# Reordered batch-norm statistics chain between the two passes (TensorE and VectorE), with renumbered semaphores

A Trainium2 kernel in raw Bass, reviewed for correctness before it was run.

## The reference

~~~python
import numpy as np
import jax
import jax.numpy as jnp
def _softmax(x, axis=-1):
    return jax.nn.softmax(x, axis=axis)
def _gelu(x):
    return jax.nn.gelu(x, approximate=True)
def _silu(x):
    return jax.nn.silu(x)
def _sigmoid(x):
    return jax.nn.sigmoid(x)
def _layernorm(x, axis=-1, eps=1e-5):
    m = jnp.mean(x, axis=axis, keepdims=True)
    v = jnp.var(x, axis=axis, keepdims=True)
    return (x - m) / jnp.sqrt(v + eps)
def _scatter_add(tgt, idx, src, axis=0):
    return tgt.at[idx].add(src)
def _segment_sum(src, seg, n):
    return jax.ops.segment_sum(src, seg, n)
kernel_name = 'mk_conv_preact_d1_conv_nhwc512_f4847f'
def setup_inputs(seed: int = 0):
    np.random.seed(seed)
    _w = jnp.asarray
    def _rec_inputs():
        import jax
        import jax.numpy as jnp
        _gk = jax.random.key(seed)
        x = -0.000125 + 0.9999 * jax.random.normal(jax.random.fold_in(_gk, 1), (16, 64, 64, 512), jnp.float32)
        return x
    x = _rec_inputs()
    def _L0_conv_setup():
        import jax, jax.numpy as jnp
        import numpy as np
        B, H, W, C, K = (16, 64, 64, 512, 128)
        EPS_L1 = 1e-09
        EPS_BN = 1e-05
        LEAK = 0.2
        key = jax.random.key(seed)
        ks = jax.random.split(key, 4)
        x = jax.random.normal(ks[0], (B, H, W, C), dtype=jnp.float32)
        Wq = jax.random.normal(ks[1], (C, C), dtype=jnp.float32) * (1.0 / np.sqrt(C))
        Mk = jax.random.normal(ks[2], (K, C), dtype=jnp.float32) * (1.0 / np.sqrt(C))
        Mv = jax.random.normal(ks[3], (C, K), dtype=jnp.float32) * (1.0 / np.sqrt(K))
        return {'x': x, 'Wq': Wq, 'bq': jnp.zeros((C,), jnp.float32), 'Mk': Mk, 'Mv': Mv, 'bv': jnp.zeros((C,), jnp.float32), 'gamma': jnp.ones((C,), jnp.float32), 'beta': jnp.zeros((C,), jnp.float32)}
    _L0_conv_all = _L0_conv_setup()
    _L0_conv_in = {k: v for k, v in _L0_conv_all.items() if k in ('Wq', 'bq', 'Mk', 'Mv', 'bv', 'gamma', 'beta', )}
    del _L0_conv_all
    return {
        "x": x,
        "L0_conv_Wq": _L0_conv_in["Wq"],
        "L0_conv_bq": _L0_conv_in["bq"],
        "L0_conv_Mk": _L0_conv_in["Mk"],
        "L0_conv_Mv": _L0_conv_in["Mv"],
        "L0_conv_bv": _L0_conv_in["bv"],
        "L0_conv_gamma": _L0_conv_in["gamma"],
        "L0_conv_beta": _L0_conv_in["beta"],
    }
def reference(x, L0_conv_Wq, L0_conv_bq, L0_conv_Mk, L0_conv_Mv, L0_conv_bv, L0_conv_gamma, L0_conv_beta):
    import jax
    import jax.numpy as jnp
    def _L0_conv_ref(x, Wq, bq, Mk, Mv, bv, gamma, beta):
        import jax, jax.numpy as jnp
        import numpy as np
        B, H, W, C, K = (16, 64, 64, 512, 128)
        EPS_L1 = 1e-09
        EPS_BN = 1e-05
        LEAK = 0.2
        b, h, w, c = x.shape
        idn = x
        q = jnp.einsum('bhwc,dc->bhwd', x, Wq) + bq
        qn = q.reshape(b, h * w, c)
        attn = jnp.einsum('bnc,kc->bnk', qn, Mk)
        attn = jax.nn.softmax(attn, axis=1)
        attn = attn / (EPS_L1 + attn.sum(axis=2, keepdims=True))
        out = jnp.einsum('bnk,ck->bnc', attn, Mv) + bv
        mean = out.mean(axis=(0, 1))
        var = out.var(axis=(0, 1))
        out = (out - mean) * jax.lax.rsqrt(var + EPS_BN) * gamma + beta
        out = out.reshape(b, h, w, c) + idn
        return jnp.where(out > 0, out, LEAK * out)
    def _gn(v, G=32, eps=1e-5):
        B_, H_, W_, C_ = v.shape
        g = v.reshape(B_, H_, W_, G, C_ // G)
        m = jnp.mean(g, axis=(1, 2, 4), keepdims=True)
        s = jnp.var(g, axis=(1, 2, 4), keepdims=True)
        return ((g - m) / jnp.sqrt(s + eps)).reshape(v.shape)
    def _ln_c(v, eps=1e-6):
        m = jnp.mean(v, axis=-1, keepdims=True)
        s = jnp.var(v, axis=-1, keepdims=True)
        return (v - m) / jnp.sqrt(s + eps)
    def _ln_t(v, eps=1e-5):
        m = jnp.mean(v, axis=-1, keepdims=True)
        s = jnp.var(v, axis=-1, keepdims=True)
        return (v - m) / jnp.sqrt(s + eps)
    def _to_tokens(v):
        B_, H_, W_, C_ = v.shape
        return v.reshape(B_, H_ * W_, C_)
    def _from_tokens(t, like):
        return t.reshape(like.shape)
    x = x + _L0_conv_ref(_gn(x), L0_conv_Wq, L0_conv_bq, L0_conv_Mk, L0_conv_Mv, L0_conv_bv, L0_conv_gamma, L0_conv_beta)
    return x
_drawn_inputs = setup_inputs
def setup_inputs(seed=0):
    import zlib
    import numpy as np
    out = dict(_drawn_inputs(seed))
    spreads = {'L0_conv_bq': (0.0, 0.1),
     'L0_conv_bv': (0.0, 0.1),
     'L0_conv_gamma': (1.0, 0.2),
     'L0_conv_beta': (0.0, 0.1)}
    factors = {}
    for name, (base, spread) in spreads.items():
        noise = np.random.default_rng([zlib.crc32(name.encode()), seed]).standard_normal(out[name].shape)
        drawn = base * np.exp(spread * noise) if base else spread * noise
        out[name] = jnp.asarray(drawn.astype(out[name].dtype))
    for name, factor in factors.items():
        out[name] = (out[name] * factor).astype(out[name].dtype)
    return out
~~~

## The kernel before

This version passed the check below.

Parts that the change does not touch are left out, as marked.

~~~python
from contextlib import ExitStack
import concourse.bass as bass
from concourse import mybir
P = 128
F32 = mybir.dt.float32
F32R = mybir.dt.float32r
ALU = mybir.AluOpType
ACT = mybir.ActivationFunctionType
AX = mybir.AxisListType
EPS_GN = 1e-5
EPS_L1 = 1e-9
EPS_BN = 1e-5
LEAK = 0.2
GROUPS = 32
LAG_XSPLIT = 8
LAG_LOGITS = 10
LAG_EXP = 18
LAG_PROBS = 20
LAG_TURN = 21
LAG_SPLIT = 22
LAG_SPILL = 24
LAG_GRAM = 23
ATTN_SLOTS = 3
LAG_LOAD = -1
XSPLIT = 2
STAGE = 3
SOFT = 12
ROT = 3
DRAIN = 16
UNROLL1 = 24
UNROLL2 = 24
X_SLOTS = 12
# ... lines 33 to 35 left out
def gated_attention_kernel(nc, x, Wq, bq, Mk, Mv, bv, gamma, beta, out):
    B, H, W_, C = x.shape
    K = Mk.shape[0]
    CH = C // P
    TOK = H * W_
    ST = 4 * P
    SB = TOK // ST
    NS = B * SB
    NTOK = B * TOK
    GC = C // GROUPS
# ... lines 46 to 48 left out
    attn_dram = nc.dram_tensor("attn_spill", [NS, P, 4 * K], F32, kind="Internal").ap()
    with ExitStack() as ctx:
        def sb(name, shape, dt=F32):
            return ctx.enter_context(nc.sbuf_tensor(name, shape, dt))
        def sem(name):
            return ctx.enter_context(nc.semaphore(name))
# ... lines 55 to 57 left out
        attn_hl = sb("attn_hl", [P, 2, 4, 2, K], F32R)
        attn_acc = sb("attn_acc", [P, 4 * K])
        AT = sb("AT", [P, CH, K])
        ATs = sb("ATs", [P, ROT, CH, K])
        MvT = sb("MvT", [P, C])
        ident = sb("ident", [P, P])
        ones = sb("ones", [P, P])
        gavg = sb("gavg", [P, P])
        vecs = sb("vecs", [16, P])
        vcol = sb("vcol", [P, 4, CH])
        half_neg = sb("half_neg", [P, CH])
        bnst = sb("bnst", [P, ROT, CH, SB, 6])
# ... lines 70 to 91 left out
        tinv = sb("tinv", [P, 4])
        mrow = sb("mrow", [1, K])
        mcol = sb("mcol", [P, 1])
        omean = sb("omean", [P, CH])
        bn_s = sb("bn_s", [P, CH])
        bn_d = sb("bn_d", [P, CH])
        bn_m = sb("bn_m", [P, CH])
        bn_t = sb("bn_t", [P, CH])
        gstd = sb("gstd", [P, B, CH])
        coef = sb("coef", [P, B, CH])
        Tcol = sb("Tcol", [P, B, CH])
        cur = sb("cur", [P, 3, 3, CH])
        with ExitStack() as first:
            def sb1(name, shape, dt=F32):
                return first.enter_context(nc.sbuf_tensor(name, shape, dt))
# ... lines 107 to 117 left out
        zs = stage[:, 0:2, :].rearrange("p s (c n) -> p s c n", c=CH)
        prod = stage[:, 2, 0:C]
        gram, gram_hl, gram_hh, gram_half, cov = (stage[:, 2, C + i * K:C + (i + 1) * K] for i in range(5))
        MvS0 = ring[:, 9, 0:C].rearrange("p (c k) -> p c k", c=CH)
        WqS = ring[:, 10, :].rearrange("p (d c) -> p d c", d=CH)
        MkS = ring[:, 11, 0:C]
        MkT = ring[:, 11, 2 * C:3 * C].rearrange("p (d k) -> p d k", d=CH)
        ps = ctx.enter_context(nc.psum_tensor("ps", [P, 8, 512], F32))
        xtb = ps[:, 0:4, :]
        logit_b = ps[:, 4, :]
        turn_b = ps[:, 5, :]
        gram_b = ps[:, 6, 0:2 * K]
        misc = ps[:, 7, :]
        q_b = ps[:, 0:3, :]
        back_b = ps[:, 3:7, :]
# ... lines 133 to 179 left out
        attn_spilled = [sem(f"attn_spilled{i}") for i in range(ATTN_SLOTS)]
        gram_parts = sem("gram_parts")
        gram_turned = sem("gram_turned")
        bn_psum = sem("bn_psum")
        bn_sbuf = sem("bn_sbuf")
        bn_self = sem("bn_self")
        bn_guess = sem("bn_guess")
        x2_loaded = [sem(f"x2_loaded{i}") for i in range(X_SLOTS)]
# ... lines 188 to 205 left out
        def since(k, j, lag, unroll=UNROLL1):
            n = unroll * k + j - lag
            return None if isinstance(n, int) and n < 0 else n
        def drained(k, j, lag):
            return isinstance(k, int) and NS - DRAIN <= UNROLL1 * k + j - lag < NS
        def probs_on_act(k, j):
            return (j - LAG_EXP) % SB >= 3 or drained(k, j, LAG_PROBS)
        def turn_bank(k, j):
            free = isinstance(k, int) and UNROLL1 * k + j >= NS + 2
            return ps[:, 0, :] if free and j % 2 else turn_b
        def pass1(eng, step):
            last = NS // UNROLL1
# ... lines 218 to 287 left out
        def _(pool):
            pool.memset(ident[:, :], 0.0).then_inc(ident_zeroed, 1)
            pool.memset(gavg[:, :], 1.0 / GC).then_inc(ident_zeroed, 1)
            pool.memset(ones[:, :], 1.0).then_inc(consts_ready, 1)
            pool.memset(half_neg[:, :], -0.5).then_inc(consts_ready, 1)
            pool.wait_ge(ident_zeroed, 2)
            pool.affine_select(out=ident[:, :], in_=ident[:, :], compare_op=ALU.not_equal, fill=1.0, base=0,
                               pattern=[[-1, P]], channel_multiplier=1).then_inc(consts_ready, 1)
            gv = gavg[:, :].rearrange("p (g c) -> p g c", c=GC)
# ... lines 297 to 299 left out
            pool.affine_select(out=gv, in_=gv, compare_op=ALU.is_ge, fill=0.0, base=GC - 1,
                               pattern=[[GC, P // GC], [0, GC]], channel_multiplier=-1).then_inc(consts_ready, 1)
            pool.memset(attn_acc[:, :], 0.0).then_inc(acc_zeroed, 1)
            pool.wait_ge(acc_zeroed, 1)
            def step(k, j):
# ... lines 305 to 307 left out
                if in_range(k, j, LAG_XSPLIT):
                    n, q = since(k, j, LAG_XSPLIT), (j - LAG_XSPLIT) % X_SLOTS
                    pool.wait_ge(x_hi_ready, n + 1)
                    pool.tensor_tensor(x_hl[:, q % 3, 1, :, :].rearrange("p c n -> p (c n)"), ring[:, q, 0:XSPLIT * ST],
                                       x_hl[:, q % 3, 0, :, :].rearrange("p c n -> p (c n)"), ALU.subtract)\
                        .then_inc(x_lo_ready, 1)
                if in_range(k, j, LAG_PROBS) and not probs_on_act(k, j):
                    pool.wait_ge(einv_ready, batch(k, j, LAG_PROBS) + 1)
                    pool.wait_ge(probs_ready, since(k, j, LAG_PROBS))
                if in_range(k, j, LAG_SPLIT):
                    n, q = since(k, j, LAG_SPLIT), (j - LAG_SPLIT) % ATTN_SLOTS
                    def add():
                        if not isinstance(k, int) or n >= 1:
                            pool.wait_ge(attn_added, n)
                        pool.tensor_tensor(attn_acc[:, :], attn_acc[:, :], attn[:, q, :], ALU.add).then_inc(attn_added, 1)
                    def split():
                        pool.wait_ge(attn_hi_ready, n + 1)
                        pool.tensor_tensor(attn_hl[:, (j - LAG_SPLIT) % 2, :, 1, :], attn[:, q, :].rearrange("p (t k) -> p t k", t=4),
                                           attn_hl[:, (j - LAG_SPLIT) % 2, :, 0, :], ALU.subtract).then_inc(attn_lo_ready, 1)
                    pool.wait_ge(attn_ready, n + 1)
                    if not drained(k, j, LAG_SPLIT):
                        add()
                        split()
                    elif j % 2:
                        add()
                    else:
                        pool.wait_ge(attn_lo_ready, n)
                        split()
                        add()
                if in_range(k, j, LAG_PROBS) and not probs_on_act(k, j):
                    q = (j - LAG_PROBS) % SOFT
                    b2 = ((j - LAG_PROBS) // SB) % ROT
                    pool.tensor_scalar(soft[:, q, :], soft[:, q, :], einv[:, b2:b2 + 1], 1.0, ALU.mult,
                                       ALU.mult).then_inc(probs_ready, 1)
            pass1(pool, step)
            pool.wait_ge(bn_sbuf, 5)
            pool.tensor_tensor(guess[:, :], var_e[:, :], half_neg[:, :], ALU.pow).then_inc(bn_guess, 1)
        @block.tensor
        def _(pe):
            pe.wait_ge(consts_ready, 4)
            def setup1():
                pe.wait_ge(mk_loaded, 16)
                for d in range(CH):
                    mm = pe.transpose(misc[:, d * P:(d + 1) * P], MkS[:, d * P:(d + 1) * P], ident[:, :])
                mm.then_inc(setup_psum, 1)
                pe.wait_ge(mv_loaded, 16)
                for c in range(CH):
                    mm = pe.transpose(logit_b[:, c * P:(c + 1) * P], MvS0[:, c, :], ident[:, :])
                mm.then_inc(setup_psum, 1)
                pe.wait_ge(vecs_loaded, 64)
                pe.transpose(turn_b[:, 0:16], vecs[:, :], ident[0:16, 0:16]).then_inc(setup_psum, 1)
            def setup2():
                pe.wait_ge(wq_loaded, 16)
                pe.wait_ge(setup_sbuf, 3)
                for c in range(CH):
                    for d in range(CH):
                        mm = pe.matmul(misc[:, c * K:(c + 1) * K], WqS[:, d, c * P:(c + 1) * P], MkT[:, d, :],
                                       start=(d == 0), stop=(d == CH - 1))
                mm.then_inc(setup_psum, 1)
                for d in range(CH):
                    mm = pe.matmul(turn_b[:, 16:17], MkT[:, d, :], vcol[:, 0, d:d + 1], start=(d == 0), stop=(d == CH - 1))
                mm.then_inc(setup_psum, 1)
            def step(k, j):
                if isinstance(k, int) and UNROLL1 * k + j == 3:
# ... lines 372 to 376 left out
                s = since(k, j, 0)
                if in_range(k, j, 0):
                    pe.wait_ge(x_loaded[j % STAGE], 16 * (UNROLL1 // STAGE * k + j // STAGE + 1))
                    for h in range(2):
                        if not isinstance(k, int) or s >= 1:
                            pe.wait_ge(xt_copied, 2 * s + h - 1)
                        for c in (2 * h, 2 * h + 1):
                            for t in range(4):
                                mm = pe.transpose(xtb[:, c, t * P:(t + 1) * P], xs[:, j % STAGE, t, c * P:(c + 1) * P],
                                                  ident[:, :])
                        mm.then_inc(xt_ready, 1)
                if j % SB == 1 and in_range(k, j, SB + 1):
                    pe.wait_ge(spread_ready, batch(k, j, SB + 1) + 1)
                    pe.matmul(misc[:, 8:8 + CH], gavg[:, :], spread[:, :], start=True, stop=True).then_inc(gvar_ready, 1)
                if j % SB == 2 and in_range(k, j, SB + 2):
                    pe.wait_ge(shift_ready, batch(k, j, SB + 2) + 1)
                    par = ((j - SB - 2) // SB) % ROT
                    for c in range(CH):
                        mm = pe.matmul(misc[:, 16:17], AT[:, c, :], shift_cur[:, par, c:c + 1], start=(c == 0), stop=(c == CH - 1))
                    mm.then_inc(lshift_ready, 1)
                if in_range(k, j, LAG_LOGITS):
                    n, q = since(k, j, LAG_LOGITS), (j - LAG_LOGITS) % X_SLOTS
                    par = ((j - LAG_LOGITS) // SB) % ROT
                    if (j - LAG_LOGITS) % SB == 0:
                        pe.wait_ge(weights_ready, batch(k, j, LAG_LOGITS) + 1)
                    if not isinstance(k, int) or n >= 1:
                        pe.wait_ge(logits_copied, n)
                    for c in range(XSPLIT, CH):
                        pe.matmul(logit_b, ATs[:, par, c, :], ring[:, q, c * ST:(c + 1) * ST],
                                  start=(c == XSPLIT), stop=False, skip_group_check=True)
                    pe.wait_ge(x_lo_ready, n + 1)
                    for c in range(XSPLIT):
                        for w, v in ((0, 0), (0, 1), (1, 0)):
                            mm = pe.matmul(logit_b, A_hl[:, par, w, c, :], x_hl[:, q % 3, v, c, :], start=False,
                                           stop=(c == XSPLIT - 1 and w == 1), skip_group_check=True)
                    mm.then_inc(logits_ready, 1)
                if in_range(k, j, LAG_TURN):
                    n, q = since(k, j, LAG_TURN), (j - LAG_TURN) % SOFT
                    pe.wait_ge(probs_ready, n + 1)
                    if isinstance(k, int) and s == NS + 3:
                        pe.wait_ge(xt_copied, 2 * NS)
                    elif isinstance(k, int) and s > NS + 3:
                        pe.wait_ge(attn_ready, n - 1)
                    elif not isinstance(k, int) or n >= 1:
                        pe.wait_ge(attn_ready, n)
                    for t in range(4):
                        mm = pe.transpose(turn_bank(k, j)[:, t * P:(t + 1) * P], soft[:, q, t * P:(t + 1) * P], ident[:, :])
                    mm.then_inc(turned, 1)
                if in_range(k, j, LAG_GRAM):
                    n, q = since(k, j, LAG_GRAM), (j - LAG_GRAM) % 2
                    pe.wait_ge(attn_lo_ready, n + 1)
                    for t in range(4):
                        mm = pe.matmul(gram_b, attn_hl[:, q, t, 0, :], attn_hl[:, q, t, :, :],
                                       start=(isinstance(k, int) and n == 0 and t == 0),
                                       stop=(isinstance(k, int) and n == NS - 1 and t == 3), skip_group_check=True)
                    mm.then_inc(gram_done, 1)
                if j % SB == 0 and in_range(k, j, SB):
                    pe.wait_ge(chan_ready, batch(k, j, SB) + 1)
                    pe.matmul(misc[:, 0:CH], gavg[:, :], chan[:, :, 0], start=True, stop=True).then_inc(gmean_ready, 1)
            pass1(pe, step)
            pe.wait_ge(attn_added, NS)
            for t in range(4):
                pe.matmul(misc[0:1, 0:K], ones[:, 0:1], attn_acc[:, t * K:(t + 1) * K], start=(t == 0), stop=(t == 3))
            for t in range(4):
                mm = pe.matmul(misc[:, K:K + 1], attn_acc[:, t * K:(t + 1) * K], ones[:, 0:1], start=(t == 0), stop=(t == 3))
            mm.then_inc(bn_psum, 1)
            pe.wait_ge(gram_parts, 1)
            pe.transpose(turn_b[:, 0:K], gram_hl, ident[:, :]).then_inc(gram_turned, 1)
            pe.wait_ge(bn_sbuf, 2)
            pe.matmul(misc[:, 2 * K:3 * K], mrow[:, :], mrow[:, :], start=True, stop=True).then_inc(bn_psum, 1)
            pe.wait_ge(bn_sbuf, 3)
            pe.matmul(turn_b, cov, MvT[:, :], start=True, stop=True).then_inc(bn_psum, 1)
            pe.wait_ge(bn_sbuf, 4)
            for c in range(CH):
                pe.matmul(misc[:, 3 * K + c:3 * K + c + 1], prod[:, c * P:(c + 1) * P], ones[:, 0:1], start=True, stop=True)
            for c in range(CH):
                mm = pe.matmul(misc[:, 3 * K + 8 + c:3 * K + 9 + c], MvT[:, c * P:(c + 1) * P], mcol[:, :], start=True, stop=True)
            mm.then_inc(bn_psum, 1)
            def weights(b):
                pe.wait_ge(MvS_ready, b + 1)
                for c in range(CH):
                    mm = pe.transpose(turn2_b[:, c * P:(c + 1) * P], MvS[:, c, :], ident[:, :])
                mm.then_inc(Wout_psum, 1)
            def turn_attn(k, j):
                i = UNROLL2 * k + j
                pe.wait_ge(attn2_loaded[j % A2_SLOTS], 16 * (3 * k + j // A2_SLOTS + 1))
                if j % SB == 5 and (not isinstance(k, int) or i - 2 + SB < NS):
                    pe.wait_ge(Wout_lo_ready, 3 * k + j // SB + 2)
                elif not isinstance(i, int) or i >= 1:
                    pe.wait_ge(attnT_lo_ready, i)
                for t in range(4):
                    mm = pe.transpose(turn2_b[:, t * P:(t + 1) * P], attn2[:, j % A2_SLOTS, t * K:(t + 1) * K], ident[:, :])
                mm.then_inc(attnT_ready, 1)
            weights(0)
            pe.wait_ge(Wout_lo_ready, 1)
            turn_attn(0, 0)
            def turn_back(k, j, h):
                i = UNROLL2 * k + j
                if h == 0:
                    pe.wait_ge(leaky_done, 2 * i + 2)
                if not isinstance(i, int) or i >= 1:
                    pe.wait_ge(y_ready, 2 * i - 1 + h)
                for t in (2 * h, 2 * h + 1):
                    for c in range(CH):
                        mm = pe.transpose(back_b[:, t, c * P:(c + 1) * P], zs[:, j % 2, c, t * P:(t + 1) * P], ident[:, :])
                mm.then_inc(turned_back, 1)
            def step2(k, j):
                i = UNROLL2 * k + j
                static = isinstance(k, int)
                if not static or i + 1 < NS:
                    turn_attn(k, j + 1)
                pe.wait_ge(x2_loaded[j % X_SLOTS], 16 * (2 * k + j // X_SLOTS + 1))
                if j % SB == 0:
                    pe.wait_ge(Wout_lo_ready, 3 * k + j // SB + 1)
                for c in range(CH):
                    m = 4 * j + c
                    if not static or 4 * i + c >= 3:
                        pe.wait_ge(z_ready, 4 * i + c - 2)
                    for t in range(4):
                        xt = ring[:, j % X_SLOTS, t * C + c * P:t * C + (c + 1) * P]
                        pe.matmul(q_b[:, m % 3, t * P:(t + 1) * P], xt, ident[:, :], is_transpose=True,
                                  start=(t == 0), stop=False, skip_group_check=True)
                    if c == 0:
                        pe.wait_ge(attnT_lo_ready, i + 1)
                    W_hi, W_lo = (W[:, j // SB, c * P:(c + 1) * P] for W in (Wout_hi, Wout_lo))
                    pe.matmul(q_b[:, m % 3, :], W_hi, attnT_hi[:, j % 2, :], start=False, stop=False, skip_group_check=True)
                    pe.matmul(q_b[:, m % 3, :], W_hi, attnT_lo[:, j % 2, :], start=False, stop=False, skip_group_check=True)
                    pe.matmul(q_b[:, m % 3, :], W_lo, attnT_hi[:, j % 2, :], start=False, stop=True, skip_group_check=True)\
                      .then_inc(q_filled, 1)
                    if c % 2 and (not static or i >= 1):
                        turn_back(k, j - 1, c // 2)
                    if c == 1 and j % SB == 3 and (not static or i + SB < NS):
                        pe.wait_ge(attnT_lo_ready, i + 2)
                        weights(3 * k + j // SB + 1)
            pass2(pe, step2)
            last = NS - 1
            for h in range(2):
# ... lines 514 to 583 left out
        def _(dve):
            dve.wait_ge(consts_ready, 4)
            def setup1():
                dve.wait_ge(setup_psum, 1)
                dve.tensor_copy(ring[:, 11, 2 * C:3 * C], misc).then_inc(setup_sbuf, 1)
                dve.wait_ge(setup_psum, 2)
                dve.tensor_copy(MvT[:, :], logit_b).then_inc(setup_sbuf, 1)
                dve.wait_ge(setup_psum, 3)
                dve.tensor_copy(vcol[:, :, :].rearrange("p v c -> p (v c)"), turn_b[:, 0:16]).then_inc(setup_sbuf, 1)
            def setup2():
                dve.wait_ge(setup_psum, 4)
                dve.tensor_copy(AT[:, :, :].rearrange("p c k -> p (c k)"), misc).then_inc(setup_sbuf, 1)
                dve.wait_ge(setup_psum, 5)
                dve.tensor_copy(bias0[:, :], turn_b[:, 16:17]).then_inc(setup_sbuf, 1)
                dve.wait_ge(setup_sbuf, 5)
            def newton(n, done):
                dve.tensor_tensor(nw1[:, :], guess[:, :], guess[:, :], ALU.mult).then_inc(nw1_ready, 1)
                dve.wait_ge(nw1_ready, n)
                dve.tensor_tensor(nw2[:, :], nw1[:, :], var_e[:, :], ALU.mult).then_inc(nw2_ready, 1)
                dve.wait_ge(nw2_ready, n)
                dve.tensor_scalar(nw3[:, :], nw2[:, :], -0.5, 1.5, ALU.mult, ALU.add).then_inc(nw3_ready, 1)
                dve.wait_ge(nw3_ready, n)
                dve.tensor_tensor(done, guess[:, :], nw3[:, :], ALU.mult).then_inc(rstd_ready, 1)
                dve.wait_ge(rstd_ready, n)
            def step(k, j):
# ... lines 609 to 622 left out
                def variance():
                    if j % SB == 1 and in_range(k, j, SB + 1):
                        dve.wait_ge(gvar_ready, batch(k, j, SB + 1) + 1)
                        dve.tensor_scalar(var_e[:, :], misc[:, 8:8 + CH], EPS_GN, None, ALU.add).then_inc(var_e_ready, 1)
                if in_range(k, j, 0):
                    for h in range(2):
# ... lines 629 to 640 left out
                if j % SB == 1 and in_range(k, j, SB + 1):
# ... lines 642 to 644 left out
                    newton(b + 1, rstd_cur[:, par, :])
                    dve.tensor_tensor(shift_cur[:, par, :], misc[:, 0:CH], rstd_cur[:, par, :], ALU.mult)\
                       .then_inc(shift_ready, 1)
                    dve.tensor_tensor(ATs[:, par, :, :], AT[:, :, :],
                                      rstd_cur[:, par, :].unsqueeze(2).to_broadcast([P, CH, K]),
                                      ALU.mult).then_inc(weights_scaled, 1)
                    dve.wait_ge(weights_scaled, b + 1)
                    dve.tensor_copy(A_hl[:, par, 0, :, :], ATs[:, par, 0:XSPLIT, :]).then_inc(weights_hi, 1)
                    dve.wait_ge(weights_hi, b + 1)
                    dve.tensor_tensor(A_hl[:, par, 1, :, :], ATs[:, par, 0:XSPLIT, :], A_hl[:, par, 0, :, :],
                                      ALU.subtract).then_inc(weights_ready, 1)
                    dve.wait_ge(shift_ready, b + 1)
                    dve.tensor_copy(rstd[:, bass.ds(b, 1), :], rstd_cur[:, par:par + 1, :])
                    dve.tensor_tensor(gstd[:, bass.ds(b, 1), :], var_e[:, :].unsqueeze(1), rstd_cur[:, par:par + 1, :],
                                      ALU.mult)
                    dve.tensor_copy(shift[:, bass.ds(b, 1), :], shift_cur[:, par:par + 1, :]).then_inc(cols_kept, 1)
                if j % SB == 2 and in_range(k, j, SB + 2):
                    b1, par1 = batch(k, j, SB + 2), ((j - SB - 2) // SB) % ROT
                    dve.wait_ge(lshift_ready, b1 + 1)
                    dve.tensor_tensor(lbias[:, par1:par1 + 1], bias0[:, :], misc[:, 16:17], ALU.subtract)\
                       .then_inc(lbias_ready, 1)
                if (j - LAG_PROBS) % SB == 0 and in_range(k, j, LAG_PROBS):
                    bp, parp = batch(k, j, LAG_PROBS), ((j - LAG_PROBS) // SB) % ROT
                    dve.wait_ge(exp_ready, SB * (bp + 1))
                    dve.tensor_reduce(esum1[:, parp:parp + 1], esum[:, parp, :], AX.X, ALU.add).then_inc(esum_ready, 1)
                    dve.wait_ge(esum_ready, bp + 1)
                    dve.reciprocal(einv[:, parp:parp + 1], esum1[:, parp:parp + 1]).then_inc(einv_ready, 1)
                if in_range(k, j, LAG_LOGITS):
                    n, q = since(k, j, LAG_LOGITS), (j - LAG_LOGITS) % SOFT
                    g, parl = (j - LAG_LOGITS) % SB, ((j - LAG_LOGITS) // SB) % ROT
                    bl = batch(k, j, LAG_LOGITS)
                    dve.wait_ge(lbias_ready, bl + 1)
                    dve.wait_ge(logits_ready, n + 1)
                    if not static or n >= SOFT:
                        dve.wait_ge(turned, n - SOFT + 1)
                    dve.tensor_scalar(soft[:, q, :], logit_b, lbias[:, parl:parl + 1], None, ALU.add, ALU.max,
                                      accum_out=smax[:, parl, g:g + 1]).then_inc(logits_copied, 1)
                    if g == SB - 1:
                        dve.wait_ge(logits_copied, n + 1)
                        dve.tensor_reduce(nmax[:, parl:parl + 1], smax[:, parl, :], AX.X, ALU.max, negate=True)\
                           .then_inc(nmax_ready, 1)
                if in_range(k, j, LAG_TURN):
                    n, q = since(k, j, LAG_TURN), (j - LAG_TURN) % ATTN_SLOTS
                    tb = turn_bank(k, j).rearrange("p (t k) -> p t k", t=4)
                    dve.wait_ge(turned, n + 1)
                    dve.tensor_reduce(tsum[:, :], tb, AX.X, ALU.add).then_inc(tsum_ready, 1)
                    dve.wait_ge(tsum_ready, n + 1)
                    dve.tensor_scalar(tsum_e[:, :], tsum[:, :], EPS_L1, None, ALU.add).then_inc(tsum_e_ready, 1)
                    dve.wait_ge(tsum_e_ready, n + 1)
                    dve.reciprocal(tinv[:, :], tsum_e[:, :]).then_inc(tinv_ready, 1)
                    dve.wait_ge(tinv_ready, n + 1)
                    if not static or n >= ATTN_SLOTS:
                        dve.wait_ge(attn_spilled[q], 16 * (UNROLL1 // ATTN_SLOTS * k + (j - LAG_TURN) // ATTN_SLOTS))
                        dve.wait_ge(attn_added, n - ATTN_SLOTS + 1)
                        dve.wait_ge(attn_lo_ready, n - ATTN_SLOTS + 1)
                    dve.tensor_tensor(attn[:, q, :].rearrange("p (t k) -> p t k", t=4), tb,
                                      tinv[:, :].unsqueeze(2).to_broadcast([P, 4, K]), ALU.mult).then_inc(attn_ready, 1)
                if complete:
                    b = batch(k, j, SB)
                    dve.wait_ge(gmean_ready, b + 1)
                    dve.tensor_tensor(dev[:, :], chan[:, :, 0], misc[:, 0:CH], ALU.subtract).then_inc(dev_ready, 1)
                    dve.wait_ge(dev_ready, b + 1)
                    dve.tensor_tensor(dev2[:, :], dev[:, :], dev[:, :], ALU.mult).then_inc(dev2_ready, 1)
                    dve.wait_ge(dev2_ready, b + 1)
                    dve.tensor_tensor(spread[:, :], dev2[:, :], chan[:, :, 1], ALU.add).then_inc(spread_ready, 1)
                if drained(k, j, LAG_SPLIT) and j % 2:
                    n, q = since(k, j, LAG_SPLIT), (j - LAG_SPLIT) % ATTN_SLOTS
                    dve.wait_ge(attn_lo_ready, n)
                    dve.wait_ge(attn_hi_ready, n + 1)
                    dve.tensor_tensor(attn_hl[:, (j - LAG_SPLIT) % 2, :, 1, :], attn[:, q, :].rearrange("p (t k) -> p t k", t=4),
                                      attn_hl[:, (j - LAG_SPLIT) % 2, :, 0, :], ALU.subtract).then_inc(attn_lo_ready, 1)
            pass1(dve, step)
            dve.wait_ge(gram_done, NS)
            dve.tensor_scalar(gram_hl, gram_b[:, K:2 * K], 1.0 / NTOK, None, ALU.mult).then_inc(gram_parts, 1)
            dve.tensor_scalar(gram_hh, gram_b[:, 0:K], 1.0 / NTOK, None, ALU.mult).then_inc(gram_parts, 1)
            dve.wait_ge(gram_parts, 2)
            dve.tensor_tensor(gram_half, gram_hh, gram_hl, ALU.add).then_inc(gram_parts, 1)
            dve.wait_ge(gram_parts, 3)
            dve.wait_ge(gram_turned, 1)
            dve.tensor_tensor(gram, gram_half, turn_b[:, 0:K], ALU.add).then_inc(gram_parts, 1)
            dve.wait_ge(gram_parts, 4)
            dve.wait_ge(bn_psum, 1)
            dve.tensor_scalar(mrow[:, :], misc[0:1, 0:K], 1.0 / NTOK, None, ALU.mult).then_inc(bn_sbuf, 1)
            dve.tensor_scalar(mcol[:, :], misc[:, K:K + 1], 1.0 / NTOK, None, ALU.mult).then_inc(bn_sbuf, 1)
            dve.wait_ge(bn_sbuf, 2)
            dve.wait_ge(bn_psum, 2)
            dve.tensor_tensor(cov, gram, misc[:, 2 * K:3 * K], ALU.subtract).then_inc(bn_sbuf, 1)
            dve.wait_ge(bn_psum, 3)
            dve.tensor_tensor(prod, turn_b, MvT[:, :], ALU.mult).then_inc(bn_sbuf, 1)
            dve.wait_ge(bn_psum, 4)
            dve.tensor_scalar(var_e[:, :], misc[:, 3 * K:3 * K + CH], EPS_BN, None, ALU.add).then_inc(bn_sbuf, 1)
            dve.tensor_tensor(omean[:, :], misc[:, 3 * K + 8:3 * K + 8 + CH], vcol[:, 1, :], ALU.add).then_inc(bn_self, 1)
            dve.wait_ge(bn_sbuf, 5)
            dve.wait_ge(bn_guess, 1)
            newton(B + 1, bn_m[:, :])
            dve.tensor_tensor(bn_s[:, :], bn_m[:, :], vcol[:, 2, :], ALU.mult).then_inc(bn_sbuf, 1)
            dve.wait_ge(bn_sbuf, 6)
            dve.wait_ge(bn_self, 1)
            dve.tensor_tensor(bn_d[:, :], vcol[:, 1, :], omean[:, :], ALU.subtract).then_inc(bn_self, 1)
            dve.wait_ge(bn_self, 2)
            dve.tensor_tensor(dev[:, :], bn_d[:, :], bn_s[:, :], ALU.mult).then_inc(bn_self, 1)
            dve.wait_ge(bn_self, 3)
            dve.tensor_tensor(bn_t[:, :], dev[:, :], vcol[:, 3, :], ALU.add).then_inc(bn_self, 1)
            dve.wait_ge(bn_self, 4)
            dve.wait_ge(cols_kept, B)
            dve.tensor_tensor(Tcol[:, :, :], bn_t[:, :].unsqueeze(1).to_broadcast([P, B, CH]), shift[:, :, :],
                              ALU.subtract).then_inc(bn_self, 1)
            dve.tensor_tensor(coef[:, :, :], bn_s[:, :].unsqueeze(1).to_broadcast([P, B, CH]), gstd[:, :, :],
                              ALU.mult).then_inc(bn_self, 1)
            dve.wait_ge(bn_self, 6)
            def columns(b, b3):
                dve.tensor_copy(cur[:, b3, 0:1, :], rstd[:, bass.ds(b, 1), :])
                dve.tensor_copy(cur[:, b3, 1:2, :], Tcol[:, bass.ds(b, 1), :])
                dve.tensor_copy(cur[:, b3, 2:3, :], coef[:, bass.ds(b, 1), :]).then_inc(cur_ready, 1)
                dve.wait_ge(cur_ready, b + 1)
                dve.wait_ge(mv2_loaded, 16)
                if not isinstance(b, int) or b >= 1:
                    dve.wait_ge(Wout_psum, b)
                dve.tensor_tensor(MvS[:, :, :], MvC[:, :, :], cur[:, b3, 2, :].unsqueeze(2).to_broadcast([P, CH, K]),
                                  ALU.mult).then_inc(MvS_ready, 1)
            def split_weights(b, b3):
                dve.wait_ge(Wout_hi_ready, b + 1)
                dve.tensor_tensor(Wout_lo[:, b3, :], turn2_b, Wout_hi[:, b3, :], ALU.subtract).then_inc(Wout_lo_ready, 1)
            def split_attn(k, j):
                dve.wait_ge(attnT_hi_ready, UNROLL2 * k + j + 1)
                dve.tensor_tensor(attnT_lo[:, j % 2, :], turn2_b, attnT_hi[:, j % 2, :], ALU.subtract)\
                   .then_inc(attnT_lo_ready, 1)
            columns(0, 0)
            split_weights(0, 0)
            split_attn(0, 0)
            def finish(k, j, h):
                xh = ring[:, j % X_SLOTS, 2 * h * C:2 * (h + 1) * C].rearrange("p (t c) -> p t c", t=2)
                dve.wait_ge(turned_back, 2 * (UNROLL2 * k + j) + h + 1)
                dve.tensor_tensor(xh, back_b[:, 2 * h:2 * h + 2, :], xh, ALU.add).then_inc(y_ready, 1)
            def step2(k, j):
                i = UNROLL2 * k + j
                static = isinstance(k, int)
                if not static or i + 1 < NS:
                    split_attn(k, j + 1)
                if j % SB == 2 and (not static or i + SB < NS):
                    columns(3 * k + j // SB + 1, (j // SB + 1) % 3)
                for h in range(2):
                    z = zs[:, j % 2, 2 * h:2 * h + 2, :]
                    dve.wait_ge(z_ready, 4 * i + 2 * h + 2)
                    dve.scalar_tensor_tensor(out=z, in0=z, scalar=LEAK, in1=z, op0=ALU.mult, op1=ALU.max)\
                       .then_inc(leaky_done, 1)
                    if not static or i >= 1:
                        finish(k, j - 1, h)
                    if h == 0 and j % SB == 3 and (not static or i + SB < NS):
                        split_weights(3 * k + j // SB + 1, (j // SB + 1) % 3)
            pass2(dve, step2)
            last = NS - 1
            for h in range(2):
                finish(last // UNROLL2, last % UNROLL2, h)
_INS = ["x", "L0_conv_Wq", "L0_conv_bq", "L0_conv_Mk", "L0_conv_Mv", "L0_conv_bv", "L0_conv_gamma", "L0_conv_beta"]
def kernel(**inputs):
    import numpy as _np
    import concourse.bacc as _bacc
    from concourse import mybir as _mybir
    from concourse.bass_utils import run_bass_kernel_spmd as _run
    nc = _bacc.Bacc("TRN2", target_bir_lowering=False, num_devices=1)
    arrays, args = {}, []
    for name in _INS:
        a = _np.ascontiguousarray(inputs[name])
        arrays[f"in_{name}_dram"] = a
        args.append(nc.dram_tensor(f"in_{name}_dram", a.shape, _mybir.dt.from_np(a.dtype), kind="ExternalInput").ap())
    shape = inputs["x"].shape
    args.append(nc.dram_tensor("out_0_dram", shape, _mybir.dt.float32, kind="ExternalOutput").ap())
    gated_attention_kernel(nc, *args)
# ... lines 814 to 816 left out
~~~

## The change

The change shortens the serial stretch between pass 1 and pass 2, where the batch-norm statistics are formed from the Gram matrix and the attention sums. The Gram transpose is issued first. The mean-row product and its outer product run ahead of the mean column, and the output mean is computed while the variance product is still being prepared. `bn_psum` now counts six finer stages, so VectorE picks up each result as soon as it lands. `coef` and `bn_d` move earlier to fill waiting time.

~~~diff
--- before.py
+++ after.py
@@ -433,25 +433,28 @@
                 if j % SB == 0 and in_range(k, j, SB):
                     pe.wait_ge(chan_ready, batch(k, j, SB) + 1)
                     pe.matmul(misc[:, 0:CH], gavg[:, :], chan[:, :, 0], start=True, stop=True).then_inc(gmean_ready, 1)
             pass1(pe, step)
+            pe.wait_ge(gram_parts, 1)
+            pe.transpose(turn_b[:, 0:K], gram_hl, ident[:, :]).then_inc(gram_turned, 1)
             pe.wait_ge(attn_added, NS)
             for t in range(4):
-                pe.matmul(misc[0:1, 0:K], ones[:, 0:1], attn_acc[:, t * K:(t + 1) * K], start=(t == 0), stop=(t == 3))
+                mm = pe.matmul(misc[0:1, 0:K], ones[:, 0:1], attn_acc[:, t * K:(t + 1) * K], start=(t == 0), stop=(t == 3))
+            mm.then_inc(bn_psum, 1)
+            pe.wait_ge(bn_sbuf, 1)
+            pe.matmul(misc[:, 2 * K:3 * K], mrow[:, :], mrow[:, :], start=True, stop=True).then_inc(bn_psum, 1)
             for t in range(4):
                 mm = pe.matmul(misc[:, K:K + 1], attn_acc[:, t * K:(t + 1) * K], ones[:, 0:1], start=(t == 0), stop=(t == 3))
             mm.then_inc(bn_psum, 1)
-            pe.wait_ge(gram_parts, 1)
-            pe.transpose(turn_b[:, 0:K], gram_hl, ident[:, :]).then_inc(gram_turned, 1)
             pe.wait_ge(bn_sbuf, 2)
-            pe.matmul(misc[:, 2 * K:3 * K], mrow[:, :], mrow[:, :], start=True, stop=True).then_inc(bn_psum, 1)
+            pe.matmul(turn_b, cov, MvT[:, :], start=True, stop=True).then_inc(bn_psum, 1)
             pe.wait_ge(bn_sbuf, 3)
-            pe.matmul(turn_b, cov, MvT[:, :], start=True, stop=True).then_inc(bn_psum, 1)
+            for c in range(CH):
+                mm = pe.matmul(misc[:, 3 * K + 8 + c:3 * K + 9 + c], MvT[:, c * P:(c + 1) * P], mcol[:, :], start=True, stop=True)
+            mm.then_inc(bn_psum, 1)
             pe.wait_ge(bn_sbuf, 4)
             for c in range(CH):
-                pe.matmul(misc[:, 3 * K + c:3 * K + c + 1], prod[:, c * P:(c + 1) * P], ones[:, 0:1], start=True, stop=True)
-            for c in range(CH):
-                mm = pe.matmul(misc[:, 3 * K + 8 + c:3 * K + 9 + c], MvT[:, c * P:(c + 1) * P], mcol[:, :], start=True, stop=True)
+                mm = pe.matmul(misc[:, 3 * K + c:3 * K + c + 1], prod[:, c * P:(c + 1) * P], ones[:, 0:1], start=True, stop=True)
             mm.then_inc(bn_psum, 1)
             def weights(b):
                 pe.wait_ge(MvS_ready, b + 1)
                 for c in range(CH):
@@ -724,34 +727,35 @@
             dve.tensor_tensor(gram, gram_half, turn_b[:, 0:K], ALU.add).then_inc(gram_parts, 1)
             dve.wait_ge(gram_parts, 4)
             dve.wait_ge(bn_psum, 1)
             dve.tensor_scalar(mrow[:, :], misc[0:1, 0:K], 1.0 / NTOK, None, ALU.mult).then_inc(bn_sbuf, 1)
-            dve.tensor_scalar(mcol[:, :], misc[:, K:K + 1], 1.0 / NTOK, None, ALU.mult).then_inc(bn_sbuf, 1)
-            dve.wait_ge(bn_sbuf, 2)
             dve.wait_ge(bn_psum, 2)
             dve.tensor_tensor(cov, gram, misc[:, 2 * K:3 * K], ALU.subtract).then_inc(bn_sbuf, 1)
             dve.wait_ge(bn_psum, 3)
+            dve.tensor_scalar(mcol[:, :], misc[:, K:K + 1], 1.0 / NTOK, None, ALU.mult).then_inc(bn_sbuf, 1)
+            dve.wait_ge(bn_psum, 4)
             dve.tensor_tensor(prod, turn_b, MvT[:, :], ALU.mult).then_inc(bn_sbuf, 1)
-            dve.wait_ge(bn_psum, 4)
+            dve.wait_ge(bn_psum, 5)
+            dve.tensor_tensor(omean[:, :], misc[:, 3 * K + 8:3 * K + 8 + CH], vcol[:, 1, :], ALU.add).then_inc(bn_self, 1)
+            dve.wait_ge(bn_self, 1)
+            dve.tensor_tensor(bn_d[:, :], vcol[:, 1, :], omean[:, :], ALU.subtract).then_inc(bn_self, 1)
+            dve.wait_ge(bn_psum, 6)
             dve.tensor_scalar(var_e[:, :], misc[:, 3 * K:3 * K + CH], EPS_BN, None, ALU.add).then_inc(bn_sbuf, 1)
-            dve.tensor_tensor(omean[:, :], misc[:, 3 * K + 8:3 * K + 8 + CH], vcol[:, 1, :], ALU.add).then_inc(bn_self, 1)
             dve.wait_ge(bn_sbuf, 5)
             dve.wait_ge(bn_guess, 1)
             newton(B + 1, bn_m[:, :])
             dve.tensor_tensor(bn_s[:, :], bn_m[:, :], vcol[:, 2, :], ALU.mult).then_inc(bn_sbuf, 1)
             dve.wait_ge(bn_sbuf, 6)
-            dve.wait_ge(bn_self, 1)
-            dve.tensor_tensor(bn_d[:, :], vcol[:, 1, :], omean[:, :], ALU.subtract).then_inc(bn_self, 1)
             dve.wait_ge(bn_self, 2)
             dve.tensor_tensor(dev[:, :], bn_d[:, :], bn_s[:, :], ALU.mult).then_inc(bn_self, 1)
-            dve.wait_ge(bn_self, 3)
+            dve.tensor_tensor(coef[:, :, :], bn_s[:, :].unsqueeze(1).to_broadcast([P, B, CH]), gstd[:, :, :],
+                              ALU.mult).then_inc(bn_self, 1)
+            dve.wait_ge(bn_self, 4)
             dve.tensor_tensor(bn_t[:, :], dev[:, :], vcol[:, 3, :], ALU.add).then_inc(bn_self, 1)
-            dve.wait_ge(bn_self, 4)
+            dve.wait_ge(bn_self, 5)
             dve.wait_ge(cols_kept, B)
             dve.tensor_tensor(Tcol[:, :, :], bn_t[:, :].unsqueeze(1).to_broadcast([P, B, CH]), shift[:, :, :],
                               ALU.subtract).then_inc(bn_self, 1)
-            dve.tensor_tensor(coef[:, :, :], bn_s[:, :].unsqueeze(1).to_broadcast([P, B, CH]), gstd[:, :, :],
-                              ALU.mult).then_inc(bn_self, 1)
             dve.wait_ge(bn_self, 6)
             def columns(b, b3):
                 dve.tensor_copy(cur[:, b3, 0:1, :], rstd[:, bass.ds(b, 1), :])
                 dve.tensor_copy(cur[:, b3, 1:2, :], Tcol[:, bass.ds(b, 1), :])
~~~

## The check

The check is the build for the chip, then a run in the instruction-level simulator with its race detector on. The run must end, and the outputs must be finite and agree with the reference within bounds. The ways it can end:

A. it passes
B. a data race: two accesses to the same memory (SBUF, PSUM or DRAM) that nothing orders, a PSUM bank conflict among them
C. a semaphore race: a wait that different increments can meet, or an increment or clear that is not ordered with a wait and can change what the wait sees
D. deadlock or hang: instructions wait on each other for ever, whether the build finds the cycle, the simulator stops, or the run times out
E. NaN or inf turns up in an output or on the way
F. wrong values: finite, but they differ from the reference by more than the check allows
G. a read of memory that was never written or still holds another tile's data, or an access out of bounds
H. the build refuses the kernel: no space, an operand or instruction that the hardware rules do not allow, or a check of the builder such as low-precision accumulation
I. the chip stops the program with an error

## The review, before the run

Sizes: C=512, K=128, CH=4, SB=8, NS=128. `ps` is `[P, 8, 512]` fp32, so each `ps[:, i, :]` is one 2 KiB bank. `misc` is bank 7, `turn_b` is bank 5 and `gram_b` is bank 6.

**Counts.**
- TensorE raises `bn_psum` in this order: mean row 1, outer product 2, mean column 3, `cov` product 4, output mean 5, variance 6. VectorE waits for 1 to 6 in that order.
- VectorE raises `bn_sbuf`: `mrow` 1, `cov` 2, `mcol` 3, `prod` 4, `var_e` 5, `bn_s` 6. TensorE waits for 1, 2, 3 and 4 before using `mrow`, `cov`, `mcol` and `prod`. GpSimd's wait for 5 still means `var_e`.
- `bn_self`: `omean` 1, `bn_d` 2, `dev` 3, `coef` 4, `bn_t` 5, `Tcol` 6. Each wait covers its operands. All increments come from one in-order engine, so no wait is ambiguous.

**Deadlock.** The transpose now waits for `gram_parts` 1 before `attn_added`. `gram_parts` 1 needs only `gram_done` = NS, which pass 1 delivers. VectorE then needs `gram_turned`, which is already issued ahead of the sums. No cycle is visible.

**SBUF.** `coef` now reads `gstd` before `wait_ge(cols_kept, B)`. The `gstd` writes are earlier VectorE instructions, and VectorE has since waited on its own later increments (`gram_parts` 4, `bn_sbuf` 6). They are covered the same way `cols_kept` covered them. `dev`, `bn_d` and `mcol` are each waited for before use.

**PSUM accumulation.** Groups in `misc` are now issued one after another and never interleaved. A `start` that clears bits in bank 7 therefore hits no open group.

**PSUM bank 7, first place.** After the outer product TensorE signals `bn_psum` 2 and goes straight on, with no wait:

`mm = pe.matmul(misc[:, K:K + 1], attn_acc[...], ones[:, 0:1], ...)`

At `bn_psum` 2 VectorE starts:

`dve.tensor_tensor(cov, gram, misc[:, 2 * K:3 * K], ALU.subtract)`

TensorE writes column 128 on all partitions while VectorE reads columns 256 to 383 on all partitions. The bytes differ, but the bank and all four quadrants are the same. TensorE has passed only `bn_sbuf` 1, which is `mrow`; the `cov` read raises 2, which TensorE awaits only after these four matmuls. VectorE awaits `bn_psum` 3 only after the read. Nothing orders them in either direction.

The Trainium skill's PSUM page says two engines must not touch one bank and quadrant together, even at disjoint columns, and that the chip raises a collision instead of stalling. In time the overlap is likely: four fp32 matmuls, each with a 128-column weight load, follow directly while VectorE reads 128 elements per lane.

In the old order the sums of both shapes finished before `bn_psum` 1. The outer product then waited for `bn_sbuf` 2, so both reads of bank 7 were over.

**PSUM bank 7, second place.** TensorE waits for `bn_sbuf` 4 (`prod`) and then writes `misc[:, 3 * K + c:...]`, columns 384 to 387. VectorE, once past `prod` and `bn_psum` 5, reads `misc[:, 3 * K + 8:3 * K + 8 + CH]` for `omean`. `bn_sbuf` 4 is raised before that read, and the read raises only `bn_self`, which TensorE never awaits. The old code put both groups before one `bn_psum` increment.

**Other bank uses.**
- The `mrow` read is closed by `bn_sbuf` 1 before the outer product.
- The `mcol` read can overlap only the `turn_b` matmul, in bank 5.
- The `prod` read of `turn_b` can overlap only writes to bank 7.
- The `gram_hh` read is in bank 6 while the transpose writes bank 5.

**Numerics.** The formulas and scale factors are unchanged.

The rest of the visible kernel keeps engines apart by whole banks: `turn_bank` alternates banks, `q_b` rotates three, and `back_b` is split by half. That supports reading these two places as faults. Least trust goes to the mean-column matmuls beside the `cov` read. The doubt left is whether the race detector judges PSUM by bank or by bytes.

Chances: A 18%, B 75%, C 2%, D 1%, E 0.5%, F 1%, G 0.5%, H 1%, I 1%.

Forecast: B

## The result

The version failed with a data race.

~~~text
PsumBankConflict: PSUM bank conflict (core 0): DVE READ(ps) and the earlier PE WRITE(ps) both use PSUM bank 7, partitions 0-31, and nothing orders them: the earlier instruction is PE instruction #4231 and engine DVE is only synchronized with PE instructions through #4227. Two engines may not access one 2048-byte PSUM bank within the same 32-partition quadrant at the same time, reads included and whether or not their bytes overlap (here partitions 0-127 on PE and 0-127 on DVE): the bank is one single-ported RAM per partition and the hardware does not arbitrate. On trn2 the NEFF runs to completion and NRT reports TRAINIUM_NC_ERROR_TYPE_PSUM_COLLISION (NRT_EXEC_COMPLETED_WITH_ERR, code 1004), a colliding read can return corrupted data and a colliding Activation or DVE write is mostly dropped; measured for every pairing of a PE write, an Activation read or write and a DVE read or write in one block, clean across quadrants and across banks. Order the two with a semaphore wait, or put them on different banks. (neuron-cc's scheduler fences such pairs, in a pass concourse does not run; Tile serializes the accesses to each PSUM bank.)
Prior Instruction I-4517 :  PE Matmult out=[dt.float32@ps_set+3712:[[4096, 128], [1, 1]]] in=[dt.float32@ones_set:[[128, 128], [1, 1]], dt.float32@attn_acc_set+384:[[512, 128], [1, 128]]] start_tensor_calc=False stop_tensor_calc=True tile_size=(128, 128) tile_position=(0, 0)  update:S[bn_psum]++1
Current Instruction I-12232 : DVE TensorTensor wait:S[bn_psum]>=2 out=[dt.float32@stage_set+5120:[[6144, 128], [1, 128]]] in=[dt.float32@stage_set+4608:[[6144, 128], [1, 128]], dt.float32@ps_set+3840:[[4096, 128], [1, 128]]] op=AluOpType.subtract  update:S[bn_sbuf]++1
~~~

## The repair

A later version passed the same check. Against the failing version:

~~~diff
--- before.py
+++ after.py
@@ -437,25 +437,25 @@
             pe.wait_ge(gram_parts, 1)
             pe.transpose(turn_b[:, 0:K], gram_hl, ident[:, :]).then_inc(gram_turned, 1)
             pe.wait_ge(attn_added, NS)
             for t in range(4):
                 mm = pe.matmul(misc[0:1, 0:K], ones[:, 0:1], attn_acc[:, t * K:(t + 1) * K], start=(t == 0), stop=(t == 3))
             mm.then_inc(bn_psum, 1)
             pe.wait_ge(bn_sbuf, 1)
             pe.matmul(misc[:, 2 * K:3 * K], mrow[:, :], mrow[:, :], start=True, stop=True).then_inc(bn_psum, 1)
             for t in range(4):
-                mm = pe.matmul(misc[:, K:K + 1], attn_acc[:, t * K:(t + 1) * K], ones[:, 0:1], start=(t == 0), stop=(t == 3))
+                mm = pe.matmul(logit_b[:, 0:1], attn_acc[:, t * K:(t + 1) * K], ones[:, 0:1], start=(t == 0), stop=(t == 3))
             mm.then_inc(bn_psum, 1)
             pe.wait_ge(bn_sbuf, 2)
             pe.matmul(turn_b, cov, MvT[:, :], start=True, stop=True).then_inc(bn_psum, 1)
             pe.wait_ge(bn_sbuf, 3)
             for c in range(CH):
-                mm = pe.matmul(misc[:, 3 * K + 8 + c:3 * K + 9 + c], MvT[:, c * P:(c + 1) * P], mcol[:, :], start=True, stop=True)
+                mm = pe.matmul(logit_b[:, 8 + c:9 + c], MvT[:, c * P:(c + 1) * P], mcol[:, :], start=True, stop=True)
             mm.then_inc(bn_psum, 1)
             pe.wait_ge(bn_sbuf, 4)
             for c in range(CH):
                 mm = pe.matmul(misc[:, 3 * K + c:3 * K + c + 1], prod[:, c * P:(c + 1) * P], ones[:, 0:1], start=True, stop=True)
             mm.then_inc(bn_psum, 1)
             def weights(b):
                 pe.wait_ge(MvS_ready, b + 1)
                 for c in range(CH):
                     mm = pe.transpose(turn2_b[:, c * P:(c + 1) * P], MvS[:, c, :], ident[:, :])
@@ -725,23 +725,23 @@
             dve.wait_ge(gram_parts, 3)
             dve.wait_ge(gram_turned, 1)
             dve.tensor_tensor(gram, gram_half, turn_b[:, 0:K], ALU.add).then_inc(gram_parts, 1)
             dve.wait_ge(gram_parts, 4)
             dve.wait_ge(bn_psum, 1)
             dve.tensor_scalar(mrow[:, :], misc[0:1, 0:K], 1.0 / NTOK, None, ALU.mult).then_inc(bn_sbuf, 1)
             dve.wait_ge(bn_psum, 2)
             dve.tensor_tensor(cov, gram, misc[:, 2 * K:3 * K], ALU.subtract).then_inc(bn_sbuf, 1)
             dve.wait_ge(bn_psum, 3)
-            dve.tensor_scalar(mcol[:, :], misc[:, K:K + 1], 1.0 / NTOK, None, ALU.mult).then_inc(bn_sbuf, 1)
+            dve.tensor_scalar(mcol[:, :], logit_b[:, 0:1], 1.0 / NTOK, None, ALU.mult).then_inc(bn_sbuf, 1)
             dve.wait_ge(bn_psum, 4)
             dve.tensor_tensor(prod, turn_b, MvT[:, :], ALU.mult).then_inc(bn_sbuf, 1)
             dve.wait_ge(bn_psum, 5)
-            dve.tensor_tensor(omean[:, :], misc[:, 3 * K + 8:3 * K + 8 + CH], vcol[:, 1, :], ALU.add).then_inc(bn_self, 1)
+            dve.tensor_tensor(omean[:, :], logit_b[:, 8:8 + CH], vcol[:, 1, :], ALU.add).then_inc(bn_self, 1)
             dve.wait_ge(bn_self, 1)
             dve.tensor_tensor(bn_d[:, :], vcol[:, 1, :], omean[:, :], ALU.subtract).then_inc(bn_self, 1)
             dve.wait_ge(bn_psum, 6)
             dve.tensor_scalar(var_e[:, :], misc[:, 3 * K:3 * K + CH], EPS_BN, None, ALU.add).then_inc(bn_sbuf, 1)
             dve.wait_ge(bn_sbuf, 5)
             dve.wait_ge(bn_guess, 1)
             newton(B + 1, bn_m[:, :])
             dve.tensor_tensor(bn_s[:, :], bn_m[:, :], vcol[:, 2, :], ALU.mult).then_inc(bn_sbuf, 1)
             dve.wait_ge(bn_sbuf, 6)
~~~

## Which parts matter

Each of these was run through the same check:

- the repair without its part at lines 452 to 452 (from `mm = pe.matmul(misc[:, 3 * K + 8 + c:3 * K + 9 + c], MvT[:, c * P:(c +`) of the failing version: gave wrong values ("output 0 (16, 64, 64, 512): relative error 4.270e+01 (under 2e-2 is asked for); farthest at (5, 55, 25, 393): 336.0259704589844 for 3.1533823013305664")
- the repair without its part at lines 734 to 734 (from `dve.tensor_scalar(mcol[:, :], misc[:, K:K + 1], 1.0 / NTOK, None, ALU.`) of the failing version: gave wrong values ("output 0 (16, 64, 64, 512): relative error 3.026e-01 (under 2e-2 is asked for); farthest at (0, 27, 18, 373): 7.726014614105225 for 5.181517124176025")
- only the part of the repair at lines 446 to 446 (from `mm = pe.matmul(misc[:, K:K + 1], attn_acc[:, t * K:(t + 1) * K], ones[`) of the failing version: failed with a data race, as before
- only the part of the repair at lines 452 to 452 (from `mm = pe.matmul(misc[:, 3 * K + 8 + c:3 * K + 9 + c], MvT[:, c * P:(c +`) of the failing version: failed with a data race, as before
- only the part of the repair at lines 734 to 734 (from `dve.tensor_scalar(mcol[:, :], misc[:, K:K + 1], 1.0 / NTOK, None, ALU.`) of the failing version: failed with a data race, as before
- only the part of the repair at lines 738 to 738 (from `dve.tensor_tensor(omean[:, :], misc[:, 3 * K + 8:3 * K + 8 + CH], vcol`) of the failing version: failed with a data race, as before

## Why

**The fault.** The change moved the outer product ahead of the mean column and left both in `misc`, which is bank 7 of `ps`. TensorE now runs:

`pe.matmul(misc[:, 2 * K:3 * K], mrow[:, :], mrow[:, :], ...)`, which raises `bn_psum` to 2, and then, with no wait, four matmuls into `misc[:, K:K + 1]`, the last of which raises `bn_psum` to 3.

VectorE leaves `dve.wait_ge(bn_psum, 2)` and reads `misc[:, 2 * K:3 * K]` for `cov`. Only the end of that read raises `bn_sbuf` to 2, and TensorE waits for that value after the four matmuls. VectorE waits for `bn_psum` 3 only after the read. Neither engine orders the pair.

**The message.** Bank 7 starts at element 7 × 512 = 3584.
- The write at `ps_set+3712` is 3584 + 128, the mean column. It reads `attn_acc_set+384`, so it is t = 3.
- The read at `ps_set+3840` is 3584 + 256, the `cov` operand.
- VectorE is synchronized through PE #4227 and the writer is #4231. That fits #4227 being the outer product and the four mean-column matmuls being #4228 to #4231.

The bytes are disjoint, but the bank and the partitions are the same.

**A second pair of the same kind.** TensorE passes `bn_sbuf` 4 (`prod`) and writes `misc[:, 3 * K + c:3 * K + c + 1]`. VectorE may not have finished its `omean` read of `misc[:, 3 * K + 8:3 * K + 8 + CH]`, which comes after `prod` and raises only `bn_self`. The failing run's message does not name this pair.

The run with only line 446 is evidence for it. There the mean-column write is already out of bank 7, yet a data race is still found. By the code, this pair is the one left. That run's message is not printed, so the pair is inferred.

**The repair.** It puts the mean column and the output mean in `logit_b`, bank 4.
- Line 446 moves the mean-column write out of the bank that `cov` is read from. This removes the first pair.
- Line 738 moves the `omean` read out of the bank that the variance matmuls write. This removes the second pair.
- Lines 734 and 452 move the other end of each transfer, so that reader and writer agree. Leaving either out gave wrong values and no reported race: `mcol` or `omean` then read old contents of the other bank.

No single part was enough. The runs with only 452, only 734 or only 738 leave the first pair in place and raced. The repair without 446 and the repair without 738 were not run; by the code each would bring back its own race.

This is a cure, not a silenced check. In bank 4, the `mcol` read ends before the output-mean write because TensorE waits for `bn_sbuf` 3, and the `omean` read meets only writes to bank 7. In bank 7, the `cov` read is closed by `bn_sbuf` 2 before the variance matmuls.

The rest of the reordering (the earlier transpose, `bn_d`, `coef` and the renumbered waits) stayed in the passing version and is not the fault.

**Not settled.** Extra waits in place of the bank moves would also order both pairs, but would give back overlap; not run.

## On a chip

Yes, if the two accesses overlap in time. The Trainium skill's PSUM page reports that a TensorE write and a VectorE access to one bank and quadrant raise `PSUM_COLLISION` (status 1004) even at disjoint columns, and that colliding reads mostly return wrong data. Nothing shown times this kernel on a chip.

## The review in hindsight

The review forecast B, and the first place it named is the pair in the tool message. The deciding step was to set each new `bn_psum` increment against what TensorE does next, instead of only matching counts: "TensorE has passed only `bn_sbuf` 1, which is `mrow`; the `cov` read raises 2, which TensorE awaits only after these four matmuls."

It then compared banks and quadrants rather than bytes, and recalled that the old order finished both sums before `bn_psum` 1.

Its second place, the `omean` read beside the variance matmuls, fits the run with only line 446, which still raced after the first pair was gone.

One supporting remark was too broad: "The rest of the visible kernel keeps engines apart by whole banks". In pass 1 `misc` itself is written and read in turn and is kept safe by semaphores, for example by `shift_ready` before the write to `misc[:, 16:17]`. That did not affect the forecast.

## What to carry to other kernels

When a change splits one semaphore stage into finer ones, check what the producer does right after each new increment: if it writes the same PSUM bank that the consumer has just been released to read, and no wait between covers the end of that read, nothing orders the two. Judge this by bank and 32-partition quadrant, not by columns. When one such pair is found, look for others, since the report may name only one, as it did here. If a result is moved to another bank, move its writer and its reader together, or the reader does not get that result (here it got old data).
